# A change to a kernel

A Trainium2 kernel in raw Bass. Each change is traced through the code before it is run; then its result is given, and at the end why.

## The inputs

The reference program's inputs, by name, type and shape:

~~~text
L0_attn_x: float32 [16, 512, 128]
L0_attn_norm1_w: float32 [128]
L0_attn_in_proj_w: float32 [548, 128]
L0_attn_conv_w: float32 [288, 4]
L0_attn_conv_b: float32 [288]
L0_attn_A_log: float32 [4, 16]
L0_attn_dt_bias: float32 [4]
L0_attn_D: float32 [4]
L0_attn_out_proj_w: float32 [128, 256]
L0_attn_norm2_w: float32 [128]
L0_attn_gate_w: float32 [352, 128]
L0_attn_up_w: float32 [352, 128]
L0_attn_down_w: float32 [128, 352]
L0_ffn_weight_q: int8 [128, 128]
L0_ffn_weight_scale: float32 [128]
L0_ffn_bias: float32 [128]
~~~

## The kernel

This version passes the check below. Parts that the changes do not touch are left out, as marked.

~~~python
from contextlib import ExitStack
import numpy as np
import concourse.bass as bass
from concourse import mybir
ALU = mybir.AluOpType
ACT = mybir.ActivationFunctionType
AX = mybir.AxisListType
F32 = mybir.dt.float32
BF16 = mybir.dt.bfloat16
I8 = mybir.dt.int8
I32 = mybir.dt.int32
P = 128
NB, SEQ = 16, 512
BP = 2
PAIRS = NB // BP
T = BP * SEQ
NT = T // P
CB = SEQ // P
NH, DH, NS = 4, 64, 16
DI = NH * DH
NF = 352
FT = [128, 128, 96]
SUB = 32
NSUB = P // SUB
TAPS = 4
BCW = T // 4
ROUND = 1.5 * 2.0 ** 23
TWO_PI = 6.283185
BIG = 1e35
SEM_DMA = 16
C_CW, C_CB, C_BCW, C_BCB, C_D, C_DTB, C_ALOG, C_PHASE, C_N1, C_N2 = 0, 8, 10, 14, 15, 17, 18, 19, 20, 21
N_COLS = 22
R_ID, R_ONES, R_MASK, R_ALOG, R_WS, R_BIAS, R_SELB, R_SELC = 0, 1, 2, 3, 4, 5, 6, 10
N_ROWS = 14
def reused(engine, sem, n):
    if not (isinstance(n, int) and n == 0):
        engine.wait_ge(sem, n)
def build(nc, x, w_in, w_rep, w_gu, w_out, w_down, w_q, cols, rows, out):
    x_t = x.rearrange("b (c p) d -> (b c) p d", p=P)
    out_t = out.rearrange("b (c p) d -> (b c) p d", p=P)
    with ExitStack() as ctx:
# ... lines 42 to 47 left out
        win = sb("win", [P, 2 * DI + 2 * NS])
        wrep = sb("wrep", [P, P])
        wgu = sb("wgu", [P, 2, NF])
        wo = sb("wo", [P, 2, P])
        wd = sb("wd", [P, 3, P])
        wq8 = sb("wq8", [P, P // 4], I32)
        wq = sb("wq", [P, P], BF16)
        col = sb("col", [P, N_COLS])
        row = sb("row", [P, N_ROWS, P])
# ... lines 57 to 60 left out
        ones = sb("ones", [P, SEQ])
# ... lines 62 to 77 left out
        xscl = sb("xscl", [P, 2, NT])
        st = sb("st", [P, 8, NT])
        hst = sb("hst", [P, 4, NT])
        xrT = sb("xrT", [P, BP, SEQ + TAPS - 1])
        xqT = sb("xqT", [P, 2, T], BF16)
        u = sb("u", [P, 2, 2, T])
        uT = sb("uT", [P, NT, DI])
        sz = sb("sz", [P, 2, T])
        bc = sb("bc", [P, BCW])
        bcs = sb("bcs", [P, BCW])
        bcn = sb("bcn", [P, BCW])
# ... lines 89 to 93 left out
        th = sb("th", [P, BP, SEQ + 1])
        rk = sb("rk", [P, BP, SEQ + 1])
        qs = sb("qs", [P, BP, SEQ])
        kf = sb("kf", [P, BP, SEQ])
        kc = sb("kc", [P, NT, NSUB, P])
        qc = sb("qc", [P, NT, P])
        q0 = sb("q0", [P, NT, P])
        ke = sb("ke", [P, NT, P])
        rho = sb("rho", [P, NT])
        keT = sb("keT", [P, CB, P])
        gs = sb("gs", [P, NH, SEQ])
        sbd = sb("sbd", [P, CB - 1, DI])
        h = sb("h", [P, NT, P])
        hnT = sb("hnT", [P, T])
        sg = sb("sg", [P, T])
        ff = sb("ff", [P, 3, T])
        g = sb("g", [P, NT, P])
        res = sb("res", [P, NT, P])
        W0 = ps("W0", [P, T])
        W1 = ps("W1", [P, T])
        W2 = ps("W2", [P, T])
        X = ps("X", [P, 2, DI])
        Y = ps("Y", [P, SEQ])
        Yb = Y[:, :].bitcast(BF16)
# ... lines 118 to 122 left out
        (xrT_mm, xrT_ready, xqT_mm, xqT_ready, dt_mm, u_mm, bc_mm, ss_mm, z_mm, rep_mm, uT_mm,
         u_tap, u_conv, u_ready, bc_tap, bc_conv, bc_silu, bc_sq, ss_guard, ss_ln, bcn_ready,
         sz_ready, uT_ready) = sems(
            "xrT_mm xrT_ready xqT_mm xqT_ready dt_mm u_mm bc_mm ss_mm z_mm rep_mm uT_mm "
            "u_tap u_conv u_ready bc_tap bc_conv bc_silu bc_sq ss_guard ss_ln bcn_ready "
            "sz_ready uT_ready")
        (sp_min, sp_exp, sp_ln, dt_ready, x2, lg_ready, sr_steps, lam_ready, atan_in, atan, turns,
         th_ready, th_round, frac, qs_ready, fabs, ks_ready, big_ready, kc_diff, qc_diff, ke_diff,
         kc_exp, qc_exp, q0_exp, ke_exp, rho_ready, kw, kb, kf_ready, qf, kc_ready, qc_ready, q0_ready,
         ke_ready) = sems(
            "sp_min sp_exp sp_ln dt_ready x2 lg_ready sr_steps lam_ready atan_in atan turns "
            "th_ready th_round frac qs_ready fabs ks_ready big_ready kc_diff qc_diff ke_diff "
            "kc_exp qc_exp q0_exp ke_exp rho_ready kw kb kf_ready qf kc_ready qc_ready q0_ready ke_ready")
        (keT_mm, keT_ready, g_mm, gs_ready, ku_mm, state, o_mm, skip_added, yg_ready, out_mm, h_ready,
         hstats, h_mv, h_rstd_t, h_rstd, hn_ready, hnT_mm, hnT_ready, gu_mm, gsilu, ff_ready, down_mm,
         gq_mm, g_scaled, g_wscaled, g_bias, g_ready, s_ready, sg_done, res_ready) = sems(
            "keT_mm keT_ready g_mm gs_ready ku_mm state o_mm skip_added yg_ready out_mm h_ready "
            "hstats h_mv h_rstd_t h_rstd hn_ready hnT_mm hnT_ready gu_mm gsilu ff_ready down_mm "
            "gq_mm g_scaled g_wscaled g_bias g_ready s_ready sg_done res_ready")
        ident = row[:, R_ID, :]
        loads = [(win, w_in), (wrep, w_rep), (wgu, w_gu), (wo, w_out), (wd, w_down), (wq8, w_q),
                 (col, cols), (row, rows)]
        ALL_CONST = SEM_DMA * len(loads)
        def c(k, n=1):
            return col[:, k:k + n]
# ... lines 148 to 160 left out
        def has_norm(k):
            return not isinstance(k, int) or k + 2 < PAIRS
        def chunks(a):
            return a.rearrange("p (c t) -> p c t", t=P) if len(a.shape) == 2 else a.rearrange("p b (c t) -> p (b c) t", t=P)
        @block.sync
        def _(sp_):
# ... lines 167 to 171 left out
            def stage(k, par):
                if has_norm(k):
                    sp_.wait_ge(xn_ready, NT * (k + 2))
                    sp_.dma_start(xa[:], tokens(x_t, k + 2)).then_inc(xa_in, SEM_DMA)
                if has_cur(k):
                    reused(sp_, res_ready, k)
# ... lines 178 to 183 left out
        def _(pool):
# ... lines 185 to 192 left out
            def norm_factors(m):
                pool.wait_ge(mean_var, NT * (m + 1))
                TT(st[:, 0, :], mv[:, :, 1], eps[:, 0, :], ALU.add).then_inc(rstd_t, 1)
# ... lines 196 to 198 left out
                TT(st[:, 2, :], st[:, 1, :], st[:, 1, :], ALU.mult).then_inc(r1_t, 1)
                pool.wait_ge(r1_t, 3 * m + 1)
                TT(st[:, 3, :], st[:, 2, :], mv[:, :, 1], ALU.mult).then_inc(r1_t, 1)
                pool.wait_ge(r1_t, 3 * m + 2)
                TT(st[:, 3, :], st[:, 3, :], eps[:, 1, :], ALU.add).then_inc(r1_t, 1)
# ... lines 204 to 206 left out
            norm_factors(0)
            def stage(k, par):
                n = k + 1
                if has_next(k):
                    pool.wait_ge(lam_ready, n + 1)
                    TT(lam[:], lam[:], dt[:], ALU.mult).then_inc(kw, 1)
                if has_norm(k):
                    norm_factors(k + 2)
                if has_next(k):
# ... lines 216 to 222 stand in the diff
                       ALU.subtract).then_inc(qc_diff, 1)
                    for i in range(NSUB):
                        w = SUB * (i + 1)
                        piv = SUB * i + SUB // 2 - 1
                        TT(kc[:, :, i, 0:w], big[:, :, 0:w], big[:, :, piv:piv + 1].broadcast_to([P, NT, w]),
                           ALU.subtract).then_inc(kc_diff, 1)
                if has_cur(k):
                    pool.wait_ge(h_mv, NT * (k + 1))
                    TT(hst[:, 0, :], hmv[:, :, 0], hmv[:, :, 0], ALU.mult).then_inc(h_rstd_t, 1)
                    pool.wait_ge(h_rstd_t, 3 * k + 1)
                    TT(hst[:, 1, :], hst[:, 0, :], hmv[:, :, 1], ALU.add).then_inc(h_rstd_t, 1)
                    pool.wait_ge(h_rstd_t, 3 * k + 2)
                    TT(hst[:, 1, :], hst[:, 1, :], eps[:, 1, :], ALU.add).then_inc(h_rstd_t, 1)
                    pool.wait_ge(h_rstd_t, 3 * k + 3)
                    TT(hst[:, 2, :], hst[:, 1, :], mhalf[:], ALU.pow).then_inc(h_rstd, 1)
                    pool.wait_ge(g_scaled, k + 1)
                    TT(g[:], g[:], row[:, R_WS, :].unsqueeze(1).broadcast_to([P, NT, P]), ALU.mult).then_inc(g_wscaled, 1)
                    pool.wait_ge(g_wscaled, k + 1)
                    TT(g[:], g[:], row[:, R_BIAS, :].unsqueeze(1).broadcast_to([P, NT, P]), ALU.add).then_inc(g_bias, 1)
                if has_next(k):
                    pool.wait_ge(ke_exp, n + 1)
                    pool.wait_ge(kf_ready, n + 1)
                    TT(ke[:], ke[:], chunks(kf[:]), ALU.mult).then_inc(ke_ready, 1)
                    pool.wait_ge(q0_exp, n + 1)
                    pool.wait_ge(qf, n + 1)
                    TT(q0[:], q0[:], chunks(qs[:]), ALU.mult).then_inc(q0_ready, 1)
                if has_cur(k):
                    pool.wait_ge(s_ready, k + 1)
                    pool.wait_ge(g_ready, k + 1)
                    TT(g[:], g[:], h[:], ALU.mult).then_inc(sg_done, 1)
                    pool.wait_ge(sg_done, k + 1)
                    pool.wait_ge(xf_in, SEM_DMA * (k + 1))
                    reused(pool, out_done, SEM_DMA * k)
                    TT(res[:], g[:], xf[:], ALU.add).then_inc(res_ready, 1)
            stages(pool, stage)
        @block.tensor
        def _(pe):
            mm, transpose = nc.tensor.matmul, nc.tensor.transpose
            def project(W, w, sem):
                for b in range(BP):
                    i_ = mm(W[0:w.shape[1], SEQ * b:SEQ * b + SEQ], w, xrT[:, b, TAPS - 1:], start=True, stop=True)
                i_.then_inc(sem, 1)
            def spread(W, sel, sem):
                for j in range(4):
                    i_ = mm(W[:, BCW * j:BCW * j + BCW], sel[:, j, :], bcn[:], start=True, stop=True)
                i_.then_inc(sem, 1)
            def u_to_tokens(half, n, par):
# ... lines 270 to 292 stand in the diff
                for j in range(CB - 1):
                    if j == 0:
                        reused(pe, state, 3 * (2 * k + b))
                    if j == 2:
                        pe.wait_ge(state, 3 * (2 * k + b) + 2)
                    for hh in range(NH):
                        i_ = mm(X[32 * hh:32 * hh + 32, j % 2, DH * hh:DH * hh + DH],
                                keT[:, j, 32 * hh:32 * hh + 32], uT[:, CB * b + j, DH * hh:DH * hh + DH],
                                start=True, stop=True)
                    i_.then_inc(ku_mm, 1)
            def outputs(k, b):
                pe.wait_ge(q0_ready, k + 1)
                for c_ in range(2):
# ... lines 306 to 323 stand in the diff
                for b in range(BP):
                    i_ = mm(W[0:w, SEQ * b:SEQ * b + SEQ], wgu[:, which, P * f:P * f + w], hnT[:, SEQ * b:SEQ * b + SEQ],
                            start=True, stop=True)
                i_.then_inc(gu_mm, 1)
            pe.wait_ge(dve_set, 5)
            pe.wait_ge(act_set, 7)
            pe.wait_ge(pool_set, 7)
# ... lines 331 to 408 stand in the diff
                    pe.wait_ge(yg_ready, 4 * k + 4)
                    for j in range(NT):
                        for c_ in range(2):
# ... lines 412 to 470 stand in the diff
            A = nc.scalar.activation
            act.wait_ge(const_in, ALL_CONST)
            act.preload_act_table_set("natural_log_exp_and_others")
            A(omega[:], c(C_ALOG), ACT.Exp, scale=0.5).then_inc(act_set, 1)
            A(row[:, R_ALOG, :], row[:, R_ALOG, :], ACT.Exp, scale=-0.5).then_inc(dve_set, 1)
            A(identb[:], ident, ACT.Copy).then_inc(act_set, 1)
            act.wait_ge(pool_set, 7)
            act.wait_ge(act_set, 7)
            def evacuate_keys(k, b):
                act.wait_ge(keT_mm, 2 * k + b + 1)
                reused(act, ku_mm, 3 * (2 * k + b))
# ... lines 482 to 513 stand in the diff
                    act.wait_ge(sp_exp, n + 1)
                    A(dt[:], dt[:], ACT.Ln, bias=1.0).then_inc(sp_ln, 1)
                    act.wait_ge(dt_ready, n + 1)
                    A(lg[:], dt[:], ACT.Square, scale=omega[:]).then_inc(x2, 1)
                    act.wait_ge(x2, n + 1)
                    A(lg[:], lg[:], ACT.Ln, bias=1.0).then_inc(lg_ready, 1)
                    act.wait_ge(lg_ready, n + 1)
                    A(sr[:], lg[:], ACT.Exp, scale=0.5).then_inc(sr_steps, 1)
                    A(lam[:], lg[:], ACT.Exp, scale=-0.5).then_inc(lam_ready, 1)
                    act.wait_ge(sr_steps, 3 * n + 1)
                    A(sr[:], sr[:], ACT.Ln, bias=1.0).then_inc(sr_steps, 1)
                    act.wait_ge(sr_steps, 3 * n + 2)
                    A(sr[:], sr[:], ACT.Exp, scale=-1.0).then_inc(sr_steps, 1)
                    for i, (fn, arg) in enumerate(((ACT.Ln, {}), (ACT.Exp, {"scale": 0.5}), (ACT.Ln, {"bias": tiny[:]}),
                                                   (ACT.Exp, {"scale": -1.0}))):
                        if i == 0:
                            act.wait_ge(ss_guard, n + 1)
                        else:
                            act.wait_ge(ss_ln, 4 * n + i)
                        A(bcs[:], bcs[:], fn, **arg).then_inc(ss_ln, 1)
# ... lines 534 to 547 stand in the diff
                    act.wait_ge(qc_diff, n + 1)
                    A(qc[:], qc[:], ACT.Exp, scale=0.5).then_inc(qc_exp, 1)
                    for i in range(NSUB):
                        w = SUB * (i + 1)
                        act.wait_ge(kc_diff, NSUB * n + i + 1)
                        A(kc[:, :, i, 0:w], kc[:, :, i, 0:w], ACT.Exp, scale=0.5).then_inc(kc_exp, 1)
                    reused(act, o_mm, 4 * n)
                    A(q0[:], big[:], ACT.Exp, scale=-0.5).then_inc(q0_exp, 1)
# ... lines 556 to 583 stand in the diff
            V = nc.vector
            dve.wait_ge(const_in, ALL_CONST)
            dve.wait_ge(dve_set, 1)
            V.tensor_tensor(selc[:], row[:, R_SELC:R_SELC + 4, :], row[:, R_ALOG, :].unsqueeze(1).broadcast_to([P, 4, P]), ALU.mult).then_inc(dve_set, 1)
            V.tensor_scalar(win[:], win[:], c(C_N1), None, ALU.mult).then_inc(dve_set, 1)
            V.tensor_scalar(wrep[:], wrep[:], c(C_N1), None, ALU.mult).then_inc(dve_set, 1)
            V.tensor_scalar(wgu[:], wgu[:], c(C_N2), None, ALU.mult).then_inc(dve_set, 1)
            V.tensor_copy(wq[:], wq8[:].bitcast(I8)).then_inc(act_set, 1)
            V.memset(ones[:], 1.0).then_inc(act_set, 1)
# ... lines 593 to 597 left out
            def token_stats(m):
                dve.wait_ge(xa_in, SEM_DMA * (m + 1))
                reused(dve, mean_var, NT * m)
                for j in range(NT):
                    V.bn_stats(bst[:, j, :], xa[:, j, :]).then_inc(stats, 1)
                reused(dve, r1, m)
                dve.wait_ge(stats, NT * (m + 1))
                V.memset(turn[:], 0.0)
                for j in range(NT):
                    V.bn_aggr(mv[:, j, :], bst[:, j, :]).then_inc(mean_var, 1)
            def normalise(m, par):
                dve.wait_ge(rstd, m + 1)
                for j in range(NT):
                    V.tensor_scalar(xn[:, par, j, :], xa[:, j, :], mv[:, j, 0:1], st[:, 1, j:j + 1], ALU.subtract,
                                    ALU.mult).then_inc(xn_ready, 1)
                dve.wait_ge(xn_ready, NT * (m + 1))
# ... lines 614 to 619 stand in the diff
                dve.wait_ge(xscale, m + 1)
                V.reciprocal(st[:, 7, :], xscl[:, par, :]).then_inc(rxs, 1)
                dve.wait_ge(rxs, m + 1)
                V.tensor_tensor(xs[:], xn[:, par], st[:, 7, :].unsqueeze(2).broadcast_to([P, NT, P]), ALU.mult).then_inc(xs_t, 1)
                dve.wait_ge(xs_t, m + 1)
                reused(dve, xqT_mm, m)
                V.tensor_scalar(xq[:], xs[:], ROUND, ROUND, ALU.add, ALU.subtract).then_inc(xq_ready, 1)
            def convolve(n, par, c_, W):
                dve.wait_ge(u_tap, 2 * n + c_ + 1)
                for i in range(TAPS - 1):
                    sh = TAPS - 1 - i
                    if i:
                        dve.wait_ge(u_conv, 6 * n + 3 * c_ + i)
                    uv = u[:, par, c_, :].rearrange("p (b t) -> p b t", b=BP)[:, :, sh:]
                    V.scalar_tensor_tensor(uv, W[:].rearrange("p (b t) -> p b t", b=BP)[:, :, 0:SEQ - sh],
# ... lines 635 to 643 stand in the diff
                for j in range(CB - 1):
                    dve.wait_ge(ku_mm, 3 * (2 * k + b) + max(j + 1, 2))
                    if j == 0:
                        V.tensor_copy(sbd[:, 0, :], X[:, 0, :]).then_inc(state, 1)
                    else:
                        dve.wait_ge(state, 3 * (2 * k + b) + j)
                        dve.wait_ge(rho_ready, k + 1)
                        V.scalar_tensor_tensor(sbd[:, j, :], sbd[:, j - 1, :], rho[:, CB * b + j:CB * b + j + 1],
                                               X[:, j % 2, :], ALU.mult, ALU.add).then_inc(state, 1)
            def gate_outputs(k, par, b):
                for c_ in range(2):
                    dve.wait_ge(o_mm, 2 * (2 * k + b) + c_ + 1)
                    tt = slice(SEQ * b, SEQ * b + SEQ)
                    V.scalar_tensor_tensor(u[:, par, c_, tt], u[:, par, c_, tt], c(C_D + c_), W0[:, SEQ * c_:SEQ * c_ + SEQ],
                                           ALU.mult, ALU.add).then_inc(skip_added, 1)
                    if b == 0:
                        dve.wait_ge(sz_ready, 2 * k + c_ + 1)
                    dve.wait_ge(skip_added, 2 * (2 * k + b) + c_ + 1)
# ... lines 662 to 701 stand in the diff
                    dve.wait_ge(atan, n + 1)
                    V.tensor_scalar(sr[:], sr[:], 2.0 / TWO_PI, None, ALU.mult).then_inc(turns, 1)
                    dve.wait_ge(turns, n + 1)
                    reused(dve, fabs, n)
                    for b in range(BP):
                        V.tensor_copy(th[:, b, 0:1], c(C_PHASE)).then_inc(th_ready, 1)
                        V.tensor_tensor_scan(th[:, b, 1:], ones[:], sr[:, SEQ * b:SEQ * b + SEQ], c(C_PHASE), ALU.mult,
                                             ALU.add).then_inc(th_ready, 1)
                    dve.wait_ge(th_ready, 4 * (n + 1))
                    reused(dve, ks_ready, n)
                    V.tensor_scalar(rk[:], th[:], ROUND, ROUND, ALU.add, ALU.subtract).then_inc(th_round, 1)
                    dve.wait_ge(th_round, n + 1)
                    V.tensor_tensor(th[:], th[:], rk[:], ALU.subtract).then_inc(frac, 1)
                if cur:
                    mask_scores(k, 1)
                    advance_state(k, 1)
                    gate_outputs(k, par, 1)
                if has_n:
                    dve.wait_ge(kw, n + 1)
                    dve.wait_ge(rep_mm, 2 * n + 1)
# ... lines 722 to 728 stand in the diff
                    reused(dve, sg_done, k)
                    V.tensor_tensor(h[:], chunks(W0[:]), xn[:, par], ALU.add).then_inc(h_ready, 1)
                    dve.wait_ge(h_ready, k + 1)
                    for j in range(NT):
                        V.bn_stats(hbst[:, j, :], h[:, j, :]).then_inc(hstats, 1)
                    reused(dve, h_rstd, k)
                    dve.wait_ge(hstats, NT * (k + 1))
                    V.memset(turn[:], 0.0)
                    for j in range(NT):
# ... lines 738 to 744 stand in the diff
                    dve.wait_ge(ks_ready, n + 1)
                    V.tensor_tensor(kf[:].rearrange(flat), kf[:].rearrange(flat), lam[:], ALU.mult).then_inc(kf_ready, 1)
# ... lines 747 to 760 stand in the diff
                    V.scalar_tensor_tensor(qc[:], qc[:], BIG, chunks(qs[:]), ALU.min, ALU.mult).then_inc(qc_ready, 1)
                    dve.wait_ge(kf_ready, n + 1)
                    for i in range(NSUB):
                        w = SUB * (i + 1)
                        dve.wait_ge(kc_exp, NSUB * n + i + 1)
                        i_ = V.scalar_tensor_tensor(kc[:, :, i, 0:w], kc[:, :, i, 0:w], BIG, chunks(kf[:])[:, :, 0:w],
                                                    ALU.min, ALU.mult)
# ... lines 768 to 774 stand in the diff
    from concourse.bass_utils import run_bass_kernel_spmd
    v = {k.replace("L0_attn_", "a_").replace("L0_ffn_", "f_"): np.asarray(a) for k, a in inputs.items()}
    f = np.float32
    w = v["a_in_proj_w"]
    two_i = 2 * DI + 2 * NS
    w_in = np.ascontiguousarray(w[:two_i].T)
    w_rep = np.ascontiguousarray(np.repeat(w[two_i:], 2 * NS, axis=0).T)
    w_gu = np.ascontiguousarray(np.stack([v["a_gate_w"].T, v["a_up_w"].T], axis=1))
    w_out = np.ascontiguousarray(v["a_out_proj_w"].T.reshape(2, P, P).transpose(1, 0, 2))
    w_down = np.zeros((P, 3, P), f)
    for i, n in enumerate(FT):
# ... lines 786 to 789 left out
    for m in range(2):
        cols[:, C_CW + TAPS * m:C_CW + TAPS * m + TAPS] = cw[P * m:P * m + P]
        cols[:, C_CB + m] = cb[P * m:P * m + P]
        cols[:, C_D + m] = np.repeat(v["a_D"], DH)[P * m:P * m + P]
    cols[:, C_BCW:C_BCW + TAPS] = np.tile(cw[DI:], (4, 1))
    cols[:, C_BCB] = np.tile(cb[DI:], 4)
    cols[:, C_DTB] = np.repeat(v["a_dt_bias"], 2 * NS)
# ... lines 797 to 809 left out
    rows[:, R_ONES] = (lane[:, None] // NS == lane // NS).astype(f)
# ... lines 811 to 823 left out
~~~

## The check

Each version is built for the chip and then run in the instruction-level simulator with its race detector on. The run must end, and the outputs must be finite and agree with the reference within bounds. A version can fail by a data race, a semaphore race, a deadlock, NaN or inf, wrong values, a read of memory that it has not written, or a refusal by the build. The simulator fills memory that was never written with NaN and refuses most reads of bytes that still belong to an earlier tile.

## Change 1, to the kernel above

~~~diff
--- before.py
+++ after.py
@@ -216,7 +216,7 @@
                     pool.wait_ge(big_ready, n + 1)
                     reused(pool, keT_mm, 2 * n)
                     TT(ke[:], big[:], big[:, :, P - 1:P].broadcast_to([P, NT, P]), ALU.subtract).then_inc(ke_diff, 1)
-                    reused(pool, g_mm, 2 * n)
+                    reused(pool, g_mm, 2 * NH * n)
                     sub = "p c (k t) -> p (c k) t"
                     bigs = big[:].rearrange(sub, t=SUB)
                     TT(qc[:].rearrange(sub, t=SUB), bigs[:, :, SUB // 2 - 1:SUB // 2].broadcast_to([P, NT * NSUB, SUB]), bigs,
@@ -270,23 +270,23 @@
                 for j in range(CB):
                     for c_ in range(2):
                         t0 = (half * CB + j) * P
-                        i_ = transpose(W2[:, DI * j + P * c_:DI * j + P * c_ + P], u[:, par, c_, t0:t0 + P], ident)
+                        i_ = transpose(W1[:, DI * j + P * c_:DI * j + P * c_ + P], u[:, par, c_, t0:t0 + P], ident)
                 i_.then_inc(uT_mm, 1)
             def keys_to_tokens(k, b):
                 for j in range(CB):
                     i_ = transpose(Y[:, P * j:P * j + P], ke[:, CB * b + j, :], ident)
                 i_.then_inc(keT_mm, 1)
             def scores(k, b):
-                for j in range(CB):
-                    for i in range(NSUB):
-                        for hh in range(NH):
-                            if b and i == j == 0:
-                                pe.wait_ge(gs_ready, NH * (2 * k + b - 1) + hh + 1)
-                            r = slice(32 * hh, 32 * hh + 32)
-                            G = (W1, W2)[hh // 2][:, SEQ * (hh % 2):SEQ * (hh % 2) + SEQ]
+                for hh in range(NH):
+                    if b:
+                        pe.wait_ge(gs_ready, NH * (2 * k + b - 1) + hh + 1)
+                    r = slice(32 * hh, 32 * hh + 32)
+                    G = (W1, W2)[hh // 2][:, SEQ * (hh % 2):SEQ * (hh % 2) + SEQ]
+                    for j in range(CB):
+                        for i in range(NSUB):
                             i_ = mm(G[:, P * j + SUB * i:P * j + SUB * i + SUB], kc[r, CB * b + j, i, :],
                                     qc[r, CB * b + j, SUB * i:SUB * i + SUB], start=True, stop=True)
-                i_.then_inc(g_mm, 1)
+                    i_.then_inc(g_mm, 1)
             def state_terms(k, b):
                 pe.wait_ge(keT_ready, 2 * k + b + 1)
                 pe.wait_ge(uT_ready, 2 * k + 2)
@@ -306,18 +306,17 @@
                     if b:
                         pe.wait_ge(skip_added, 4 * k + c_ + 1)
                     pe.wait_ge(gs_ready, NH * (2 * k + b) + 2 * c_ + 2)
-                    for j in range(CB):
-                        o = W0[:, SEQ * c_ + P * j:SEQ * c_ + P * j + P]
-                        if j and not c_:
+                    for e in range(2):
+                        hh = 2 * c_ + e
+                        for j in range(CB):
+                            mm(W0[DH * e:DH * e + DH, SEQ * c_ + P * j:SEQ * c_ + P * j + P],
+                               uT[:, CB * b + j, DH * hh:DH * hh + DH], gs[:, hh, P * j:P * j + P], start=(j == 0),
+                               stop=(j == 0), skip_group_check=True)
+                    for j in range(1, CB):
+                        if not c_:
                             pe.wait_ge(state, 3 * (2 * k + b) + j)
-                        if j:
-                            mm(o, sbd[:, j - 1, P * c_:P * c_ + P], q0[:, CB * b + j, :], start=True, stop=False,
-                               skip_group_check=True)
-                        for e in range(2):
-                            hh = 2 * c_ + e
-                            i_ = mm(o[DH * e:DH * e + DH, :], uT[:, CB * b + j, DH * hh:DH * hh + DH],
-                                    gs[:, hh, P * j:P * j + P], start=(j == 0), stop=True,
-                                    skip_group_check=True)
+                        i_ = mm(W0[:, SEQ * c_ + P * j:SEQ * c_ + P * j + P], sbd[:, j - 1, P * c_:P * c_ + P],
+                                q0[:, CB * b + j, :], start=False, stop=True, skip_group_check=True)
                     i_.then_inc(o_mm, 1)
             def gate_up(W, which, f):
                 w = FT[f]
@@ -331,78 +330,62 @@
             def stage(k, par):
                 n, nxt = k + 1, 1 - par
                 cur, has_n = has_cur(k), has_next(k)
+                if cur:
+                    pe.wait_ge(ke_ready, k + 1)
+                    pe.wait_ge(xqT_ready, k + 1)
+                    reused(pe, keT_ready, 2 * k)
+                    keys_to_tokens(k, 0)
                 if has_n:
                     pe.wait_ge(xr_ready, n + 1)
-                    reused(pe, sz_ready, 2 * n)
+                    reused(pe, dt_ready, n)
+                    if cur:
+                        reused(pe, s_ready, k)
                     for j in range(NT):
                         i_ = transpose(W0[:, P * j:P * j + P], xr[:, j, :], ident)
                     i_.then_inc(xrT_mm, 1)
                     pe.wait_ge(xrT_ready, n + 1)
-                    reused(pe, ss_guard, n)
                     if cur:
-                        reused(pe, keT_ready, 2 * k)
+                        pe.wait_ge(keT_ready, 2 * k + 1)
                     for j in range(4):
                         b, t0 = divmod(BCW * j, SEQ)
                         i_ = mm(Y[32 * j:32 * j + 32, 0:BCW + TAPS - 1], win[:, 2 * DI:2 * DI + 2 * NS],
                                 xrT[:, b, t0:t0 + BCW + TAPS - 1], start=True, stop=True)
                     i_.then_inc(bc_mm, 1)
-                    if cur:
-                        reused(pe, s_ready, k)
-                    project(W1, wrep[:], dt_mm)
-                    if cur:
-                        reused(pe, ff_ready, 3 * k)
-                    reused(pe, uT_ready, 2 * n)
-                    project(W2, win[:, DI:DI + P], u_mm)
-                    project(W0, win[:, DI + P:2 * DI], u_mm)
+                    project(W0, wrep[:], dt_mm)
+                if cur:
+                    pe.wait_ge(kc_ready, k + 1)
+                    pe.wait_ge(qc_ready, k + 1)
+                    pe.wait_ge(sz_ready, 2 * k + 2)
+                    scores(k, 0)
+                    state_terms(k, 0)
+                if has_n:
+                    pe.wait_ge(bc_sq, n + 1)
+                    mm(Y[:, 0:BCW], row[:, R_ONES, :], bcs[:], start=True, stop=True).then_inc(ss_mm, 1)
+                if cur:
+                    if has_n:
+                        pe.wait_ge(dt_ready, n + 1)
+                    else:
+                        pe.wait_ge(s_ready, k)
+                    outputs(k, 0)
+                if has_n:
                     pe.wait_ge(xq_ready, n + 1)
-                    pe.wait_ge(bc_conv, 3 * n + 3)
+                    pe.wait_ge(ss_guard, n + 1)
                     for j in range(NT):
                         i_ = transpose(Yb[:, P * j:P * j + P], xq[:, j, :], identb[:])
                     i_.then_inc(xqT_mm, 1)
                 if cur:
-                    pe.wait_ge(ke_ready, k + 1)
+                    scores(k, 1)
                     if has_n:
                         pe.wait_ge(xqT_ready, n + 1)
                     else:
-                        pe.wait_ge(keT_ready, 2 * k)
-                    keys_to_tokens(k, 0)
-                    pe.wait_ge(kc_ready, k + 1)
-                    pe.wait_ge(qc_ready, k + 1)
-                    if has_n:
-                        pe.wait_ge(dt_ready, n + 1)
-                        pe.wait_ge(u_conv, 6 * n + 3)
-                    else:
-                        pe.wait_ge(s_ready, k)
-                        pe.wait_ge(ff_ready, 3 * k)
-                    scores(k, 0)
-                if has_n:
-                    pe.wait_ge(bc_sq, n + 1)
-                    pe.wait_ge(xqT_ready, n + 1)
-                    if cur:
-                        pe.wait_ge(keT_ready, 2 * k + 1)
-                    mm(Y[:, 0:BCW], row[:, R_ONES, :], bcs[:], start=True, stop=True).then_inc(ss_mm, 1)
-                if cur:
-                    state_terms(k, 0)
-                    if has_n:
-                        pe.wait_ge(u_conv, 6 * n + 6)
-                    else:
-                        pe.wait_ge(sz_ready, 2 * k + 2)
-                    outputs(k, 0)
-                    if has_n:
-                        pe.wait_ge(ss_guard, n + 1)
-                    else:
                         pe.wait_ge(keT_ready, 2 * k + 1)
                     keys_to_tokens(k, 1)
-                    scores(k, 1)
                     state_terms(k, 1)
                     outputs(k, 1)
                 if has_n:
                     pe.wait_ge(bcn_ready, n + 1)
                     if cur:
                         pe.wait_ge(gs_ready, NH * (2 * k + 2))
-                    else:
-                        pe.wait_ge(dt_ready, n + 1)
-                        pe.wait_ge(u_conv, 6 * n + 3)
                     spread(W1, row[:, R_SELB:R_SELB + 4, :], rep_mm)
                     spread(W2, selc[:], rep_mm)
                 if cur:
@@ -412,59 +395,58 @@
                             i_ = mm(W0[:, P * j:P * j + P], u[:, par, c_, P * j:P * j + P], wo[:, c_, :],
                                     start=(c_ == 0), stop=(c_ == 1))
                     i_.then_inc(out_mm, 1)
-                    if has_n:
-                        pe.wait_ge(kb, n + 1)
+                if has_n:
+                    pe.wait_ge(kb, n + 1)
+                    project(W1, win[:, DI:DI + P], u_mm)
+                    pe.wait_ge(qf, n + 1)
+                    project(W2, win[:, DI + P:2 * DI], u_mm)
+                if cur:
+                    pe.wait_ge(h_ready, k + 1)
                     for j in range(NT):
-                        i_ = mm(W1[:, P * j:P * j + P], xqT[:, par, P * j:P * j + P], wq[:], start=True, stop=True)
+                        i_ = mm(W0[:, P * j:P * j + P], xqT[:, par, P * j:P * j + P], wq[:], start=True, stop=True)
                     i_.then_inc(gq_mm, 1)
-                if has_n:
-                    pe.wait_ge(u_ready, 2 * n + 2)
-                    pe.wait_ge(qf, n + 1)
-                    u_to_tokens(0, n, nxt)
-                    if cur:
-                        pe.wait_ge(g_scaled, k + 1)
-                    else:
-                        pe.wait_ge(kb, n + 1)
-                    project(W1, win[:, 0:P], z_mm)
-                if cur:
                     pe.wait_ge(hn_ready, k + 1)
+                    pe.wait_ge(g_scaled, k + 1)
                     for j in range(NT):
                         i_ = transpose(W0[:, P * j:P * j + P], hn[:, j, :], ident)
                     i_.then_inc(hnT_mm, 1)
-                if has_n:
-                    pe.wait_ge(uT_ready, 2 * n + 1)
-                    u_to_tokens(1, n, nxt)
-                if cur:
                     pe.wait_ge(hnT_ready, k + 1)
                     gate_up(W0, 0, 0)
                     if has_n:
-                        pe.wait_ge(sz_ready, 2 * n + 1)
-                    else:
-                        pe.wait_ge(g_scaled, k + 1)
+                        pe.wait_ge(u_conv, 6 * n + 3)
                     gate_up(W1, 1, 0)
                     if has_n:
-                        pe.wait_ge(uT_ready, 2 * n + 2)
+                        pe.wait_ge(u_conv, 6 * n + 6)
                     gate_up(W2, 0, 1)
                     pe.wait_ge(gsilu, 3 * k + 1)
                     gate_up(W0, 1, 1)
-                    pe.wait_ge(ff_ready, 3 * k + 1)
-                    gate_up(W1, 0, 2)
+                if has_n:
+                    pe.wait_ge(u_ready, 2 * n + 2)
+                    if cur:
+                        pe.wait_ge(ff_ready, 3 * k + 1)
+                    u_to_tokens(0, n, nxt)
+                if cur:
                     pe.wait_ge(gsilu, 3 * k + 2)
-                    gate_up(W2, 1, 2)
-                if has_n:
+                    gate_up(W2, 0, 2)
+                    pe.wait_ge(ff_ready, 3 * k + 2)
+                    gate_up(W0, 1, 2)
+                if has_n:
+                    pe.wait_ge(uT_ready, 2 * n + 1)
+                    u_to_tokens(1, n, nxt)
                     if cur:
-                        pe.wait_ge(ff_ready, 3 * k + 2)
-                    else:
-                        pe.wait_ge(u_conv, 6 * n + 6)
-                    project(W0, win[:, P:DI], z_mm)
+                        pe.wait_ge(gsilu, 3 * k + 3)
+                    project(W2, win[:, 0:P], z_mm)
                 if cur:
                     pe.wait_ge(ff_ready, 3 * k + 3)
                     for j in range(NT):
                         for f in range(3):
                             w = FT[f]
-                            i_ = mm(W1[:, P * j:P * j + P], ff[0:w, f, P * j:P * j + P], wd[0:w, f, :],
+                            i_ = mm(W0[:, P * j:P * j + P], ff[0:w, f, P * j:P * j + P], wd[0:w, f, :],
                                     start=(f == 0), stop=(f == 2))
                     i_.then_inc(down_mm, 1)
+                if has_n:
+                    pe.wait_ge(uT_ready, 2 * n + 2)
+                    project(W1, win[:, P:DI], z_mm)
             stages(pe, stage)
         @block.scalar
         def _(act):
@@ -482,32 +464,24 @@
                 A(keT[:], chunks(Y[:]), ACT.Copy).then_inc(keT_ready, 1)
             def evacuate_u(n, half):
                 act.wait_ge(uT_mm, 2 * n + half + 1)
-                A(uT[:, CB * half:CB * half + CB, :], W2[:].rearrange("p (c d) -> p c d", d=DI), ACT.Copy).then_inc(uT_ready, 1)
+                A(uT[:, CB * half:CB * half + CB, :], W1[:].rearrange("p (c d) -> p c d", d=DI), ACT.Copy).then_inc(uT_ready, 1)
             def stage(k, par):
                 n, nxt = k + 1, 1 - par
                 cur, has_n = has_cur(k), has_next(k)
-                act.preload_act_table_set("silu_and_others")
+                if not cur:
+                    act.preload_act_table_set("silu_and_others")
+                if cur:
+                    evacuate_keys(k, 0)
                 if has_n:
                     act.wait_ge(xrT_mm, n + 1)
                     A(xrT[:, :, TAPS - 1:], W0[:].rearrange("p (b t) -> p b t", b=BP), ACT.Copy).then_inc(xrT_ready, 1)
                     act.wait_ge(bc_mm, n + 1)
                     reused(act, bcn_ready, n)
                     A(bc[:], Y[:, TAPS - 1:TAPS - 1 + BCW], ACT.Identity, bias=c(C_BCB), scale=c(C_BCW + TAPS - 1)).then_inc(bc_tap, 1)
-                    for c_, W in ((0, W2), (1, W0)):
-                        act.wait_ge(u_mm, 2 * n + c_ + 1)
-                        if c_ == 0 and cur:
-                            reused(act, out_mm, k)
-                        A(u[:, nxt, c_, :], W[:], ACT.Identity, bias=c(C_CB + c_),
-                          scale=c(C_CW + TAPS * c_ + TAPS - 1)).then_inc(u_tap, 1)
                     act.wait_ge(bc_conv, 3 * n + 3)
                     A(bc[:], bc[:], ACT.Silu).then_inc(bc_silu, 1)
                     act.wait_ge(bc_silu, n + 1)
                     A(bcs[:], bc[:], ACT.Square).then_inc(bc_sq, 1)
-                    act.wait_ge(xqT_mm, n + 1)
-                    A(xqT[:, nxt, :], Yb, ACT.Copy).then_inc(xqT_ready, 1)
-                if cur:
-                    evacuate_keys(k, 0)
-                if has_n:
                     act.preload_act_table_set("natural_log_exp_and_others")
                     act.wait_ge(sp_min, n + 1)
                     A(dt[:], dt[:], ACT.Exp).then_inc(sp_exp, 1)
@@ -534,14 +508,16 @@
                     act.preload_act_table_set("trig_and_small")
                     act.wait_ge(atan_in, n + 1)
                     A(sr[:], sr[:], ACT.Arctan).then_inc(atan, 1)
-                if cur:
-                    evacuate_keys(k, 1)
-                if has_n:
+                    act.wait_ge(xqT_mm, n + 1)
+                    A(xqT[:, nxt, :], Yb, ACT.Copy).then_inc(xqT_ready, 1)
                     act.wait_ge(frac, n + 1)
                     A(qs[:], th[:, :, 1:], ACT.Sin, scale=TWO_PI).then_inc(qs_ready, 1)
                     A(rk[:], th[:], ACT.Abs).then_inc(fabs, 1)
                     act.wait_ge(fabs, n + 1)
                     A(kf[:], rk[:, :, 0:SEQ], ACT.Sin, scale=-TWO_PI, bias=quarter[:]).then_inc(ks_ready, 1)
+                if cur:
+                    evacuate_keys(k, 1)
+                if has_n:
                     act.preload_act_table_set("natural_log_exp_and_others")
                     act.wait_ge(ke_diff, n + 1)
                     A(ke[:], ke[:], ACT.Exp, scale=0.5).then_inc(ke_exp, 1)
@@ -556,28 +532,44 @@
                     reused(act, state, 6 * n)
                     A(rho[:], big[:, :, P - 1], ACT.Exp, scale=-0.5).then_inc(rho_ready, 1)
                     act.preload_act_table_set("silu_and_others")
-                    for c_ in range(2):
-                        act.wait_ge(u_conv, 6 * n + 3 * c_ + 3)
-                        A(u[:, nxt, c_, :], u[:, nxt, c_, :], ACT.Silu).then_inc(u_ready, 1)
-                    evacuate_u(n, 0)
-                    act.wait_ge(z_mm, 2 * n + 1)
-                    A(sz[:, 0, :], W1[:], ACT.Silu).then_inc(sz_ready, 1)
+                    for c_, W in ((0, W1), (1, W2)):
+                        act.wait_ge(u_mm, 2 * n + c_ + 1)
+                        if c_ == 0 and cur:
+                            reused(act, out_mm, k)
+                        A(u[:, nxt, c_, :], W[:], ACT.Identity, bias=c(C_CB + c_),
+                          scale=c(C_CW + TAPS * c_ + TAPS - 1)).then_inc(u_tap, 1)
                 if cur:
                     act.wait_ge(hnT_mm, k + 1)
                     A(hnT[:], W0[:], ACT.Copy).then_inc(hnT_ready, 1)
+                def gate(f):
+                    w = FT[f]
+                    act.wait_ge(gu_mm, 6 * k + 2 * f + 1)
+                    reused(act, ff_ready, 3 * k + f)
+                    A(sg[0:w, :], (W0, W2, W2)[f][0:w, :], ACT.Silu).then_inc(gsilu, 1)
+                def silu_u(c_):
+                    act.wait_ge(u_conv, 6 * n + 3 * c_ + 3)
+                    A(u[:, nxt, c_, :], u[:, nxt, c_, :], ACT.Silu).then_inc(u_ready, 1)
+                if cur:
+                    gate(0)
+                if has_n:
+                    silu_u(0)
+                    silu_u(1)
+                if cur:
+                    gate(1)
+                if has_n:
+                    evacuate_u(n, 0)
+                if cur:
+                    gate(2)
                 if has_n:
                     evacuate_u(n, 1)
-                if cur:
-                    for f, W in enumerate((W0, W2, W1)):
-                        w = FT[f]
-                        act.wait_ge(gu_mm, 6 * k + 2 * f + 1)
-                        reused(act, ff_ready, 3 * k + f)
-                        A(sg[0:w, :], W[0:w, :], ACT.Silu).then_inc(gsilu, 1)
+                    act.wait_ge(z_mm, 2 * n + 1)
+                    A(sz[:, 0, :], W2[:], ACT.Silu).then_inc(sz_ready, 1)
+                if cur:
                     act.wait_ge(g_bias, k + 1)
                     A(g[:], g[:], ACT.Silu).then_inc(g_ready, 1)
                 if has_n:
                     act.wait_ge(z_mm, 2 * n + 2)
-                    A(sz[:, 1, :], W0[:], ACT.Silu).then_inc(sz_ready, 1)
+                    A(sz[:, 1, :], W1[:], ACT.Silu).then_inc(sz_ready, 1)
             stages(act, stage)
         @block.vector
         def _(dve):
@@ -614,6 +606,7 @@
                 dve.wait_ge(r1, m + 1)
                 reused(dve, xrT_mm, m)
                 V.tensor_tensor(xr[:], xn[:, par], st[:, 4, :].unsqueeze(2).broadcast_to([P, NT, P]), ALU.mult).then_inc(xr_ready, 1)
+            def quantise(m, par):
                 V.tensor_reduce(st[:, 5, :], xn[:, par], AX.X, ALU.max, apply_absolute_value=True).then_inc(amax, 1)
                 dve.wait_ge(amax, m + 1)
                 V.tensor_scalar(xscl[:, par, :], st[:, 5, :], 1e-6, 1.0 / 127.0, ALU.max, ALU.mult).then_inc(xscale, 1)
@@ -635,9 +628,9 @@
                                            c(C_CW + TAPS * c_ + i), uv, ALU.mult, ALU.add).then_inc(u_conv, 1)
             mask = row[:, R_MASK, :].unsqueeze(1).broadcast_to([P, CB, P])
             def mask_scores(k, b):
-                dve.wait_ge(g_mm, 2 * k + b + 1)
                 reused(dve, o_mm, 2 * (2 * k + b))
                 for hh in range(NH):
+                    dve.wait_ge(g_mm, NH * (2 * k + b) + hh + 1)
                     G = (W1, W2)[hh // 2][:, SEQ * (hh % 2):SEQ * (hh % 2) + SEQ]
                     V.tensor_tensor(chunks(gs[:, hh, :]), chunks(G), mask, ALU.mult).then_inc(gs_ready, 1)
             def advance_state(k, b):
@@ -662,40 +655,39 @@
                     V.tensor_tensor(u[:, par, c_, tt], u[:, par, c_, tt], sz[:, c_, tt], ALU.mult).then_inc(yg_ready, 1)
             token_stats(0)
             normalise(0, 0)
+            quantise(0, 0)
             def stage(k, par):
                 n, nxt = k + 1, 1 - par
                 cur, has_n = has_cur(k), has_next(k)
-                if has_n:
-                    dve.wait_ge(dt_mm, n + 1)
-                    reused(dve, kw, n)
-                    V.tensor_scalar(dt[:], W1[:], c(C_DTB), 40.0, ALU.add, ALU.min).then_inc(sp_min, 1)
+                flat = "p b t -> p (b t)"
+                if has_n:
                     dve.wait_ge(bc_tap, n + 1)
                     for i in range(TAPS - 1):
                         if i:
                             dve.wait_ge(bc_conv, 3 * n + i)
                         V.scalar_tensor_tensor(bc[:], Y[:, i:i + BCW], c(C_BCW + i), bc[:], ALU.mult, ALU.add).then_inc(bc_conv, 1)
-                    convolve(n, nxt, 0, W2)
-                    convolve(n, nxt, 1, W0)
+                    dve.wait_ge(dt_mm, n + 1)
+                    reused(dve, kw, n)
+                    V.tensor_scalar(dt[:], W0[:], c(C_DTB), 40.0, ALU.add, ALU.min).then_inc(sp_min, 1)
                     dve.wait_ge(sp_ln, n + 1)
-                    V.scalar_tensor_tensor(dt[:], W1[:], c(C_DTB), dt[:], ALU.add, ALU.max).then_inc(dt_ready, 1)
+                    V.scalar_tensor_tensor(dt[:], W0[:], c(C_DTB), dt[:], ALU.add, ALU.max).then_inc(dt_ready, 1)
                 if cur:
                     mask_scores(k, 0)
+                    advance_state(k, 0)
                 if has_n:
                     dve.wait_ge(ss_mm, n + 1)
                     V.tensor_scalar(bcs[:], Y[:, 0:BCW], 1e-19, None, ALU.max).then_inc(ss_guard, 1)
                     dve.wait_ge(lg_ready, n + 1)
                     reused(dve, rho_ready, n)
                     V.tensor_tensor_scan(big[:].rearrange("p c t -> p (c t)"), reset[:], lg[:], 0.0, ALU.mult, ALU.add).then_inc(big_ready, 1)
-                if cur:
-                    advance_state(k, 0)
-                if has_n:
                     dve.wait_ge(sr_steps, 3 * n + 3)
                     V.scalar_tensor_tensor(sr[:], dt[:], omega[:], sr[:], ALU.mult, ALU.mult).then_inc(atan_in, 1)
+                if has_norm(k):
+                    token_stats(k + 2)
+                if has_n:
                     dve.wait_ge(ss_ln, 4 * n + 4)
                     reused(dve, rep_mm, 2 * n)
                     V.tensor_tensor(bcn[:], bc[:], bcs[:], ALU.mult).then_inc(bcn_ready, 1)
-                if has_norm(k):
-                    token_stats(k + 2)
                 if cur:
                     gate_outputs(k, par, 0)
                 if has_n:
@@ -722,7 +714,6 @@
                     V.tensor_tensor(lam[:], lam[:], W1[:], ALU.mult).then_inc(kb, 1)
                     dve.wait_ge(qs_ready, n + 1)
                     dve.wait_ge(rep_mm, 2 * n + 2)
-                    flat = "p b t -> p (b t)"
                     V.tensor_tensor(qs[:].rearrange(flat), qs[:].rearrange(flat), W2[:], ALU.mult).then_inc(qf, 1)
                 if cur:
                     dve.wait_ge(out_mm, k + 1)
@@ -738,7 +729,7 @@
                         V.bn_aggr(hmv[:, j, :], hbst[:, j, :]).then_inc(h_mv, 1)
                     dve.wait_ge(gq_mm, k + 1)
                     reused(dve, res_ready, k)
-                    V.tensor_tensor(g[:], chunks(W1[:]), xscl[:, par, :].unsqueeze(2).broadcast_to([P, NT, P]),
+                    V.tensor_tensor(g[:], chunks(W0[:]), xscl[:, par, :].unsqueeze(2).broadcast_to([P, NT, P]),
                                     ALU.mult).then_inc(g_scaled, 1)
                 if has_n:
                     dve.wait_ge(kb, n + 1)
@@ -747,14 +738,24 @@
                 if cur:
                     dve.wait_ge(h_rstd, k + 1)
                     V.tensor_tensor(hn[:], h[:], hst[:, 2, :].unsqueeze(2).broadcast_to([P, NT, P]), ALU.mult).then_inc(hn_ready, 1)
+                if has_n:
+                    convolve(n, nxt, 0, W1)
+                    convolve(n, nxt, 1, W2)
+                def feed(f):
+                    w = FT[f]
+                    dve.wait_ge(gu_mm, 6 * k + 2 * f + 2)
+                    dve.wait_ge(gsilu, 3 * k + f + 1)
+                    V.tensor_tensor(ff[0:w, f, :], sg[0:w, :], (W1, W0, W0)[f][0:w, :], ALU.mult).then_inc(ff_ready, 1)
+                if cur:
+                    feed(0)
                 if has_norm(k):
                     normalise(k + 2, par)
                 if cur:
-                    for f, W in enumerate((W1, W0, W2)):
-                        w = FT[f]
-                        dve.wait_ge(gu_mm, 6 * k + 2 * f + 2)
-                        dve.wait_ge(gsilu, 3 * k + f + 1)
-                        V.tensor_tensor(ff[0:w, f, :], sg[0:w, :], W[0:w, :], ALU.mult).then_inc(ff_ready, 1)
+                    feed(1)
+                if has_norm(k):
+                    quantise(k + 2, par)
+                if cur:
+                    feed(2)
                 if has_n:
                     dve.wait_ge(qf, n + 1)
                     dve.wait_ge(qc_exp, n + 1)
@@ -768,7 +769,7 @@
                     i_.then_inc(kc_ready, 1)
                 if cur:
                     dve.wait_ge(down_mm, k + 1)
-                    V.tensor_tensor(h[:], chunks(W1[:]), h[:], ALU.add).then_inc(s_ready, 1)
+                    V.tensor_tensor(h[:], chunks(W0[:]), h[:], ALU.add).then_inc(s_ready, 1)
             stages(dve, stage)
 def kernel(**inputs):
     import concourse.bacc as bacc
~~~

### Trace

1. Hunks in order.
- Pool: the reuse wait for `kc`/`qc` becomes `g_mm, 2 * NH * n`.
- PE helpers: `u_to_tokens` moves from W2 to W1. `scores` puts `hh` outermost with one `g_mm` per head. `outputs` issues the `uT`/`gs` products first, then the `sbd` products.
- PE stage: `keys_to_tokens(k, 0)` comes first, dt moves to W0, u to W1/W2 after `kb`/`qf`, gq to W0, gate/up to W0/W1, W2/W0, W2/W0, down to W0, and z to W2/W1.
- ACT: `evacuate_u` reads W1. Table preload, u taps, `gate(f)`, `silu_u`, xqT and sz are reordered.
- DVE: `quantise` is split out, mask waits are per head, `sp_min` follows the bc convolution, `convolve` moves late, `feed` is interleaved with normalise and `quantise`, and gq/down are read from W0.

2. Geometry. W0, W1 and W2 are 1024 fp32 wide, two banks each. X and Y are one bank each. Head `hh` has its own bank: W1 halves for 0 and 1, W2 halves for 2 and 3.

3. `g_mm` counts. Each `scores` call now adds 4. For k=0, b=1, hh=2, DVE waits 4·1+2+1=7, which is the third head of the second call. Pool at stage k needs both calls of pair k: 8(k+1) = `2 * NH * n`. For n=0 it is skipped and nothing has been read. Every consumer of the old count was changed.

4. Do row tiles collide in a bank? `kc[r, ...]` sits in row tile hh. The Trainium skill's PSUM page forbids different row tiles in the same bank at once. With hh outermost, row tile hh writes only its own bank, so neighbouring heads use different ones. For b=1 each head waits for `gs_ready` 4(2k)+hh+1, the mask read of exactly that bank. DVE reading bank hh while PE fills hh+1 touches separate banks.

5. Does the new `outputs` accumulate correctly? For c_=0, e=0, j=0: `start=True` writes partitions 0–63, columns 0–127, and clears the bits of that bank in quadrants 0 and 1. For j=1..3, `start=False` meets clear bits and overwrites. e=1 does the same for quadrants 2 and 3. The later 128-row `sbd` product for j=1..3 has `start=False` on set bits and adds. Per the PSUM page, clearing covers only the written quadrants, so e=1 leaves e=0 intact. Column block 0 has no state term, as before. The last `i_` is the j=3 sbd product, and matmuls complete in order, so `o_mm` covers all. `gs_ready` 2c_+2 covers both heads. `state` is awaited through j=3 when c_=0, which serves c_=1.

6. Y over a middle stage. The keys(0) transpose waits `xqT_ready` k+1 and `keT_ready` 2k, its two last readers. The bc product waits `keT_ready` 2k+1. ss waits `bc_sq`, which follows the ACT tap and all three DVE reads through `bc_conv` 3n+3. xqT waits `ss_guard`. keys(1) waits `xqT_ready` n+1, or `keT_ready` 2k+1 in the last stage. Each overwrite follows its readers.

7. W0 over a stage. The xr transpose waits `s_ready` k, the DVE read of the previous down product. dt waits `xrT_ready`. `outputs(k,0)` waits `dt_ready` n+1, after both DVE reads (in the last stage, `s_ready` k). `outputs(k,1)` waits `skip_added`. out waits `yg_ready` 4k+4. gq waits `h_ready`, hnT waits `g_scaled`, gate 0 waits `hnT_ready`, up 1 waits `gsilu` 3k+1, up 2 waits `ff_ready` 3k+2, and down waits `ff_ready` 3k+3. No gap in this chain.

8. W1 and W2. Scores wait `sz_ready` 2k+2, both z reads. Spread waits all `gs_ready`. u0 waits `kb` and u1 waits `qf`. Up 0 in W1 waits `u_conv` 6n+3, and gate 1 in W2 waits 6n+6. `u_to_tokens(0)` waits `ff_ready` 3k+1; with no current pair, `u_ready` 2n+2 implies both convolutions. Gate 2 waits `gsilu` 3k+2. z0 in W2 waits `gsilu` 3k+3, or the earlier `u_ready` when no pair is current. z1 in W1 waits `uT_ready` 2n+2. In the last stage, without u, `outputs(k,1)` already awaited all mask reads. ACT's `(W0, W2, W2)` and DVE's `(W1, W0, W0)` match the PE choices; z is read from W2 then W1, u from W1 then W2.

9. Can the new orders form a cycle? PE issues gu in the sequence (0,0),(1,0),(0,1),(1,1), tokens 0, (0,2),(1,2), tokens 1. ACT runs gate 0, both `silu_u`, gate 1, evacuate 0, gate 2, evacuate 1. DVE runs both convolutions, feed 0, normalise, feed 1, quantise, feed 2. Gate 1 needs feed 0 through `ff_ready` 3k+1; feed 0 needs gate 0 and gu 2; gu 2 needs convolution 0, which is ahead of it. PE's tokens 0 need `u_ready`, and ACT gives those before gate 1. Gate 2 needs gu 5, after tokens 0, which do not need ACT's evacuation. No edge points back.

10. First half for cycles. DVE stops at `sp_ln`; ACT needs `bc_conv` and `sp_min`, both already issued on DVE. PE's state terms need `state`, supplied by `advance_state(k,0)` now directly after the mask. ss follows on PE, and DVE waits for it next. ACT reaches `lg_ready` and `sr_steps` before its `ss_guard` wait. ACT waits xqT after Arctan; PE issues xqT after `outputs(k,0)`, which need nothing later from ACT. `evacuate_keys(k,1)` follows the Sin work; DVE's `frac` comes before `mask_scores(k,1)`. It runs through.

11. Moved SBUF writes. `u[:, nxt]` is guarded by `out_mm` k. `xq` and `xr` use `xqT_mm` and `xrT_mm` m=k+2, reached in stage k. `xscl[:, par]` is overwritten by `quantise` after `g_scaled` read it on DVE, in a stage with waits between. `xn[:, par]` is likewise rewritten after the h sum. `sbd` and `gs` reuse is held by `o_mm` in `mask_scores`. sz for n is written after z, behind out, which waited `yg_ready`. `xrT` is rewritten after `xrT_mm`, later on PE than the last z product.

12. Pool and norms. `token_stats(k+2)` moves before `bcn`; its `xa_in` load needs `normalise(k+1)` of the previous stage. Pool's `norm_factors(k+2)` waits only on its `mean_var` and is ahead of the g work, so `normalise` gets `rstd`.

13. Activation tables. The preload at a stage start is now only for `not cur`. A current stage follows a stage with a next pair, which ended on `silu_and_others`, so Silu on bc is valid. The last stage has no other preload. xqT's Copy under the trig set is a filler function; the ScalarE page says copy appears in every set. The `stages` loop itself is left out.

14. Weighing. No fault was found. The riskiest new access is the dt product in W0, read twice by DVE before `outputs(k,0)` overwrites it; `pe.wait_ge(dt_ready, n + 1)` closes it. The second is the `start=False` accumulation, closed by quadrant-wise clearing. The forecast is that the version passes, with residual doubt over the loop code left out.

Verdict before the run: it passes the check (chance of passing: 85 in 100).

### Result

The version passed the check.

## Why change 1 passed

A near version deadlocked:

~~~text
DeadlockException: Deadlock detected!
simulate(): machine quiescent with 43 timeline(s) still parked — deadlock:
  core 0 I-184: parked on SemWait { wait: SyncWait { sync_type: semaphore, id: 108, ant_name: Some("mean_var"), wait_mode: sem_ge_imm, wait_value: Some(24), wait_reg: None }, receive_overhead_ns: 35 }
  core 0 I-3075: parked on SemWait { wait: SyncWait { sync_type: semaphore, id: 138, ant_name: Some("ss_guard"), wait_mode: sem_ge_imm, wait_value: Some(2), wait_reg: None }, receive_overhead_ns: 8 }
[cut]
~~~

From that version to this one:

~~~diff
--- before.py
+++ after.py
@@ -674,10 +674,8 @@
                 if cur:
                     mask_scores(k, 0)
+                    advance_state(k, 0)
                 if has_n:
                     dve.wait_ge(ss_mm, n + 1)
                     V.tensor_scalar(bcs[:], Y[:, 0:BCW], 1e-19, None, ALU.max).then_inc(ss_guard, 1)
-                if cur:
-                    advance_state(k, 0)
-                if has_n:
                     dve.wait_ge(lg_ready, n + 1)
                     reused(dve, rho_ready, n)
~~~

The weakest point is the pairing of PE's `state_terms(k, 0)` with DVE's `advance_state(k, 0)`. The rule comes from the code: PE issues `state_terms(k, 0)` before the `ss_mm` product, and inside it `j == 2` waits `state >= 3 * (2 * k + b) + 2`. DVE must therefore give two `state` increments before it waits for `ss_mm`. The passing version does so, because `advance_state(k, 0)` stands directly after `mask_scores(k, 0)`. Its first two steps need `ku_mm` 2, which PE gives before its own wait.

In the near version DVE waits `ss_mm >= n + 1` first. With k=0, n=1, PE stops at `state >= 2` and never issues the product for `ss_mm` 2, while DVE stops at `ss_mm >= 2`. The message names two victims. `ss_guard` 2 is n+1, a wait that both ACT and PE hold; ACT is the likely one, since PE stops earlier. `mean_var` 24 is NT·(m+1) with NT=8, m=2: Pool's `norm_factors(2)`, whose `token_stats(2)` lies behind DVE's stall. The PE and DVE pair itself is in the cut part, so likely.

The kernel before change 1 had `advance_state` after `ss_guard` too; there PE issued the `ss_mm` product before `state_terms(k, 0)`.

On a chip. No chip run of this version is shown, and a pass in the simulator leaves that open.

The trace in hindsight. The forecast was right. Step 10 decided it: "state terms need `state`, supplied by `advance_state(k,0)` now directly after the mask", with ss next on PE. It omits the values, `state` 2 at `j == 2` and `ku_mm` 2, but closes the risk.

Step 12 is false in "waits only on its `mean_var`": the printed code also waits `r1_t` 3m+1 and 3m+2. Pool raises both counts itself just before, so the conclusion stands. That step also rests on left-out lines of `norm_factors`, and step 13 on the left-out `stages` loop.

Step 14 ranked the dt product in W0 as riskiest; the near run puts the break at `state` against `ss_mm`. The result settles the doubt over the loop code for the simulator only.

To carry over. When a change reorders matmul groups on PE, check each wait inside a helper such as `j == 2` in `state_terms`: the engine that raises that count must do so before it waits for anything PE issues later.
